# Completion semaphores for the dense-feature and folded-weight loads that feed the top MLP of a two-pass DLRM tower

A Trainium2 kernel in raw Bass, reviewed for correctness before it was run.

## The reference

~~~python
import numpy as np
import jax
import jax.numpy as jnp
def _softmax(x, axis=-1):
    return jax.nn.softmax(x, axis=axis)
def _gelu(x):
    return jax.nn.gelu(x, approximate=True)
def _silu(x):
    return jax.nn.silu(x)
def _sigmoid(x):
    return jax.nn.sigmoid(x)
def _layernorm(x, axis=-1, eps=1e-05):
    m = jnp.mean(x, axis=axis, keepdims=True)
    v = jnp.var(x, axis=axis, keepdims=True)
    return (x - m) / jnp.sqrt(v + eps)
def _scatter_add(tgt, idx, src, axis=0):
    return tgt.at[idx].add(src)
def _segment_sum(src, seg, n):
    return jax.ops.segment_sum(src, seg, n)
kernel_name = 'mk_dlrm_tower_d1_rec_r8_578936'
def setup_inputs(seed: int=0):
    np.random.seed(seed)
    _w = jnp.asarray
    def _rec_inputs():
        import jax
        import jax.numpy as jnp
        _tk = jax.random.key(seed)
        dense_ctx = jax.random.normal(jax.random.fold_in(_tk, 190), (1024, 16), jnp.float32)
        ids = jnp.stack([jax.random.randint(jax.random.fold_in(_tk, 200 + f), (1024,), 0, v, jnp.int32) for f, v in enumerate([1250, 125000, 12500, 12500, 1250, 1000, 1000, 125000, 1000, 125000, 12500, 1250, 1250, 1250, 1000, 12500, 1000, 1250, 1250, 1250, 1000, 1250, 1000, 1000, 12500, 1000, 1250, 12500, 1000, 1250, 1000, 1000])], axis=1)
        tbl_0 = 0.05 * jax.random.normal(jax.random.fold_in(_tk, 500 + 0), (1250, 64), jnp.float32)
        tbl_1 = 0.05 * jax.random.normal(jax.random.fold_in(_tk, 500 + 1), (125000, 64), jnp.float32)
        tbl_2 = 0.05 * jax.random.normal(jax.random.fold_in(_tk, 500 + 2), (12500, 64), jnp.float32)
        tbl_3 = 0.05 * jax.random.normal(jax.random.fold_in(_tk, 500 + 3), (12500, 64), jnp.float32)
        tbl_4 = 0.05 * jax.random.normal(jax.random.fold_in(_tk, 500 + 4), (1250, 64), jnp.float32)
        tbl_5 = 0.05 * jax.random.normal(jax.random.fold_in(_tk, 500 + 5), (1000, 64), jnp.float32)
        tbl_6 = 0.05 * jax.random.normal(jax.random.fold_in(_tk, 500 + 6), (1000, 64), jnp.float32)
        tbl_7 = 0.05 * jax.random.normal(jax.random.fold_in(_tk, 500 + 7), (125000, 64), jnp.float32)
        tbl_8 = 0.05 * jax.random.normal(jax.random.fold_in(_tk, 500 + 8), (1000, 64), jnp.float32)
        tbl_9 = 0.05 * jax.random.normal(jax.random.fold_in(_tk, 500 + 9), (125000, 64), jnp.float32)
        tbl_10 = 0.05 * jax.random.normal(jax.random.fold_in(_tk, 500 + 10), (12500, 64), jnp.float32)
        tbl_11 = 0.05 * jax.random.normal(jax.random.fold_in(_tk, 500 + 11), (1250, 64), jnp.float32)
        tbl_12 = 0.05 * jax.random.normal(jax.random.fold_in(_tk, 500 + 12), (1250, 64), jnp.float32)
        tbl_13 = 0.05 * jax.random.normal(jax.random.fold_in(_tk, 500 + 13), (1250, 64), jnp.float32)
        tbl_14 = 0.05 * jax.random.normal(jax.random.fold_in(_tk, 500 + 14), (1000, 64), jnp.float32)
        tbl_15 = 0.05 * jax.random.normal(jax.random.fold_in(_tk, 500 + 15), (12500, 64), jnp.float32)
        tbl_16 = 0.05 * jax.random.normal(jax.random.fold_in(_tk, 500 + 16), (1000, 64), jnp.float32)
        tbl_17 = 0.05 * jax.random.normal(jax.random.fold_in(_tk, 500 + 17), (1250, 64), jnp.float32)
        tbl_18 = 0.05 * jax.random.normal(jax.random.fold_in(_tk, 500 + 18), (1250, 64), jnp.float32)
        tbl_19 = 0.05 * jax.random.normal(jax.random.fold_in(_tk, 500 + 19), (1250, 64), jnp.float32)
        tbl_20 = 0.05 * jax.random.normal(jax.random.fold_in(_tk, 500 + 20), (1000, 64), jnp.float32)
        tbl_21 = 0.05 * jax.random.normal(jax.random.fold_in(_tk, 500 + 21), (1250, 64), jnp.float32)
        tbl_22 = 0.05 * jax.random.normal(jax.random.fold_in(_tk, 500 + 22), (1000, 64), jnp.float32)
        tbl_23 = 0.05 * jax.random.normal(jax.random.fold_in(_tk, 500 + 23), (1000, 64), jnp.float32)
        tbl_24 = 0.05 * jax.random.normal(jax.random.fold_in(_tk, 500 + 24), (12500, 64), jnp.float32)
        tbl_25 = 0.05 * jax.random.normal(jax.random.fold_in(_tk, 500 + 25), (1000, 64), jnp.float32)
        tbl_26 = 0.05 * jax.random.normal(jax.random.fold_in(_tk, 500 + 26), (1250, 64), jnp.float32)
        tbl_27 = 0.05 * jax.random.normal(jax.random.fold_in(_tk, 500 + 27), (12500, 64), jnp.float32)
        tbl_28 = 0.05 * jax.random.normal(jax.random.fold_in(_tk, 500 + 28), (1000, 64), jnp.float32)
        tbl_29 = 0.05 * jax.random.normal(jax.random.fold_in(_tk, 500 + 29), (1250, 64), jnp.float32)
        tbl_30 = 0.05 * jax.random.normal(jax.random.fold_in(_tk, 500 + 30), (1000, 64), jnp.float32)
        tbl_31 = 0.05 * jax.random.normal(jax.random.fold_in(_tk, 500 + 31), (1000, 64), jnp.float32)
        _rk = jax.random.fold_in(_tk, 7)
        W_top1 = 0.0606339 * jax.random.normal(jax.random.fold_in(_tk, 801), (272, 512), jnp.float32)
        W_top2 = 0.0441942 * jax.random.normal(jax.random.fold_in(_tk, 802), (512, 256), jnp.float32)
        W_top3 = 0.0625 * jax.random.normal(jax.random.fold_in(_tk, 803), (256, 1), jnp.float32)
        b_top1 = jnp.zeros((512,), jnp.float32)
        b_top2 = jnp.zeros((256,), jnp.float32)
        return (dense_ctx, ids, tbl_0, tbl_1, tbl_2, tbl_3, tbl_4, tbl_5, tbl_6, tbl_7, tbl_8, tbl_9, tbl_10, tbl_11, tbl_12, tbl_13, tbl_14, tbl_15, tbl_16, tbl_17, tbl_18, tbl_19, tbl_20, tbl_21, tbl_22, tbl_23, tbl_24, tbl_25, tbl_26, tbl_27, tbl_28, tbl_29, tbl_30, tbl_31, W_top1, b_top1, W_top2, b_top2, W_top3)
    dense_ctx, ids, tbl_0, tbl_1, tbl_2, tbl_3, tbl_4, tbl_5, tbl_6, tbl_7, tbl_8, tbl_9, tbl_10, tbl_11, tbl_12, tbl_13, tbl_14, tbl_15, tbl_16, tbl_17, tbl_18, tbl_19, tbl_20, tbl_21, tbl_22, tbl_23, tbl_24, tbl_25, tbl_26, tbl_27, tbl_28, tbl_29, tbl_30, tbl_31, W_top1, b_top1, W_top2, b_top2, W_top3 = _rec_inputs()
    def _L0_rec_setup():
        import jax, jax.numpy as jnp
        import numpy as np
        EMB_DIM = 64
        NUM_FIELDS = 32
        NUM_PAIRS = NUM_FIELDS * (NUM_FIELDS - 1) // 2
        D1 = 256
        BATCH = 256
        key = jax.random.key(seed)
        k1, k2, k3 = jax.random.split(key, 3)
        feat_emb = jax.random.normal(k1, (BATCH, NUM_FIELDS, EMB_DIM), dtype=jnp.float32)
        lim_k = float(np.sqrt(6.0 / (EMB_DIM + EMB_DIM)))
        kernel = jax.random.uniform(k2, (EMB_DIM, NUM_PAIRS, EMB_DIM), minval=-lim_k, maxval=lim_k, dtype=jnp.float32)
        lim_w = float(np.sqrt(6.0 / (NUM_PAIRS + D1)))
        W = jax.random.uniform(k3, (D1, NUM_PAIRS), minval=-lim_w, maxval=lim_w, dtype=jnp.float32)
        b = jnp.zeros((D1,), dtype=jnp.float32)
        return {'feat_emb': feat_emb, 'kernel': kernel, 'W': W, 'b': b}
    _L0_rec_all = _L0_rec_setup()
    _L0_rec_in = {k: v for k, v in _L0_rec_all.items() if k in ('kernel', 'W', 'b')}
    del _L0_rec_all
    return {'dense_ctx': dense_ctx, 'ids': ids, 'tbl_0': tbl_0, 'tbl_1': tbl_1, 'tbl_2': tbl_2, 'tbl_3': tbl_3, 'tbl_4': tbl_4, 'tbl_5': tbl_5, 'tbl_6': tbl_6, 'tbl_7': tbl_7, 'tbl_8': tbl_8, 'tbl_9': tbl_9, 'tbl_10': tbl_10, 'tbl_11': tbl_11, 'tbl_12': tbl_12, 'tbl_13': tbl_13, 'tbl_14': tbl_14, 'tbl_15': tbl_15, 'tbl_16': tbl_16, 'tbl_17': tbl_17, 'tbl_18': tbl_18, 'tbl_19': tbl_19, 'tbl_20': tbl_20, 'tbl_21': tbl_21, 'tbl_22': tbl_22, 'tbl_23': tbl_23, 'tbl_24': tbl_24, 'tbl_25': tbl_25, 'tbl_26': tbl_26, 'tbl_27': tbl_27, 'tbl_28': tbl_28, 'tbl_29': tbl_29, 'tbl_30': tbl_30, 'tbl_31': tbl_31, 'W_top1': W_top1, 'b_top1': b_top1, 'W_top2': W_top2, 'b_top2': b_top2, 'W_top3': W_top3, 'L0_rec_kernel': _L0_rec_in['kernel'], 'L0_rec_W': _L0_rec_in['W'], 'L0_rec_b': _L0_rec_in['b']}
def reference(dense_ctx, ids, tbl_0, tbl_1, tbl_2, tbl_3, tbl_4, tbl_5, tbl_6, tbl_7, tbl_8, tbl_9, tbl_10, tbl_11, tbl_12, tbl_13, tbl_14, tbl_15, tbl_16, tbl_17, tbl_18, tbl_19, tbl_20, tbl_21, tbl_22, tbl_23, tbl_24, tbl_25, tbl_26, tbl_27, tbl_28, tbl_29, tbl_30, tbl_31, W_top1, b_top1, W_top2, b_top2, W_top3, L0_rec_kernel, L0_rec_W, L0_rec_b):
    import jax
    import jax.numpy as jnp
    def _L0_rec_ref(feat_emb, kernel, W, b):
        import jax, jax.numpy as jnp
        import numpy as np
        EMB_DIM = 64
        NUM_FIELDS = 32
        NUM_PAIRS = NUM_FIELDS * (NUM_FIELDS - 1) // 2
        D1 = 256
        BATCH = 256
        num_fields = feat_emb.shape[1]
        rows, cols = np.triu_indices(num_fields, k=1)
        p = feat_emb[:, rows, :]
        q = feat_emb[:, cols, :]
        pij = jnp.einsum('bpe,dpe,bpd->bp', p, kernel, q)
        return pij @ W.T + b
    e = jnp.stack([tbl_0[ids[:, 0]], tbl_1[ids[:, 1]], tbl_2[ids[:, 2]], tbl_3[ids[:, 3]], tbl_4[ids[:, 4]], tbl_5[ids[:, 5]], tbl_6[ids[:, 6]], tbl_7[ids[:, 7]], tbl_8[ids[:, 8]], tbl_9[ids[:, 9]], tbl_10[ids[:, 10]], tbl_11[ids[:, 11]], tbl_12[ids[:, 12]], tbl_13[ids[:, 13]], tbl_14[ids[:, 14]], tbl_15[ids[:, 15]], tbl_16[ids[:, 16]], tbl_17[ids[:, 17]], tbl_18[ids[:, 18]], tbl_19[ids[:, 19]], tbl_20[ids[:, 20]], tbl_21[ids[:, 21]], tbl_22[ids[:, 22]], tbl_23[ids[:, 23]], tbl_24[ids[:, 24]], tbl_25[ids[:, 25]], tbl_26[ids[:, 26]], tbl_27[ids[:, 27]], tbl_28[ids[:, 28]], tbl_29[ids[:, 29]], tbl_30[ids[:, 30]], tbl_31[ids[:, 31]]], axis=1)
    z = _L0_rec_ref(e, L0_rec_kernel, L0_rec_W, L0_rec_b)
    z = z.reshape(z.shape[0], -1)
    h = jnp.concatenate([z, dense_ctx], axis=1)
    h = jnp.maximum(h @ W_top1 + b_top1, 0.0)
    h = jnp.maximum(h @ W_top2 + b_top2, 0.0)
    y = h @ W_top3
    return y
_drawn_inputs = setup_inputs
def setup_inputs(seed=0):
    import zlib
    import numpy as np
    out = dict(_drawn_inputs(seed))
    spreads = {'b_top1': (0.0, 0.1), 'b_top2': (0.0, 0.1), 'L0_rec_b': (0.0, 0.1)}
    factors = {'tbl_0': 3.415,
     'tbl_1': 3.217,
     'tbl_2': 3.405,
     'tbl_3': 3.231,
     'tbl_4': 3.594,
     'tbl_5': 3.265,
     'tbl_6': 3.116,
     'tbl_7': 3.077,
     'tbl_8': 3.344,
     'tbl_9': 2.946,
     'tbl_10': 3.409,
     'tbl_11': 3.097,
     'tbl_12': 3.148,
     'tbl_13': 3.492,
     'tbl_14': 3.197,
     'tbl_15': 3.256,
     'tbl_16': 3.382,
     'tbl_17': 3.08,
     'tbl_18': 3.412,
     'tbl_19': 2.936,
     'tbl_20': 3.023,
     'tbl_21': 3.476,
     'tbl_22': 3.531,
     'tbl_23': 3.113,
     'tbl_24': 3.219,
     'tbl_25': 3.124,
     'tbl_26': 3.24,
     'tbl_27': 3.385,
     'tbl_28': 3.569,
     'tbl_29': 3.36,
     'tbl_30': 3.25,
     'tbl_31': 3.29}
    for name, (base, spread) in spreads.items():
        noise = np.random.default_rng([zlib.crc32(name.encode()), seed]).standard_normal(out[name].shape)
        drawn = base * np.exp(spread * noise) if base else spread * noise
        out[name] = jnp.asarray(drawn.astype(out[name].dtype))
    for name, factor in factors.items():
        out[name] = (out[name] * factor).astype(out[name].dtype)
    return out
~~~

## The kernel before

This version failed with a semaphore race:

~~~text
SemaphoreRace: SP (I-410) increments semaphore 131:dense_in from 256 to 272 and is not ordered after PE (I-3426)'s wait for it >= 256, which can be met by SP (I-194) (incremented it to 16), SP (I-195) (incremented it to 32), SP (I-196) (incremented it to 48), SP (I-197) (incremented it to 64), SP (I-198) (incremented it to 80), SP (I-199) (incremented it to 96), SP (I-200) (incremented it to 112), SP (I-201) (incremented it to 128), SP (I-303) (incremented it to 144), SP (I-304) (incremented it to 160), SP (I-305) (incremented it to 176), SP (I-306) (incremented it to 192), SP (I-307) (incremented it to 208), SP (I-308) (incremented it to 224), SP (I-309) (incremented it to 240), SP (I-310) (incremented it to 256) and also by SP (I-195) (incremented it to 32), SP (I-196) (incremented it to 48), SP (I-197) (incremented it to 64), SP (I-198) (incremented it to 80), SP (I-199) (incremented it to 96), SP (I-200) (incremented it to 112), SP (I-201) (incremented it to 128), SP (I-303) (incremented it to 144), SP (I-304) (incremented it to 160), SP (I-305) (incremented it to 176), SP (I-306) (incremented it to 192), SP (I-307) (incremented it to 208), SP (I-308) (incremented it to 224), SP (I-309) (incremented it to 240), SP (I-310) (incremented it to 256) and this update: on hardware t [cut]
~~~

~~~python
import numpy as np
import concourse.bass as bass
from concourse import mybir
from contextlib import ExitStack
F32 = mybir.dt.float32
F32R = mybir.dt.float32r
I32 = mybir.dt.int32
ALU = mybir.AluOpType
ACT = mybir.ActivationFunctionType
FIELDS, DIM, BATCH, DENSE = 32, 64, 1024, 16
P = 128
ROWS = 512
PASSES = BATCH // ROWS
BT = ROWS // P
BLOCKS = FIELDS // 2
NBLOCKS = PASSES * BLOCKS
UNITS = BLOCKS * BLOCKS
STEPS = UNITS // 2
NSTEPS = PASSES * STEPS
QUADS = STEPS // 2
NQUADS = PASSES * QUADS
CHUNK = 16
CHUNKS = UNITS // CHUNK
QUAD_UNITS = 4
KSLOTS = 8
BUFS = 3
AHEAD = 2
K_AHEAD = 3
XSLOTS = 6
EARLY = 8
Q_UNITS = 64
QUARTERS = UNITS // Q_UNITS
Q_QUADS = Q_UNITS // QUAD_UNITS
C_OUT, H1, H2 = 256, 512, 256
PAIR_ROWS = QUARTERS * P
def pass_units():
    units = []
    for n in range(BLOCKS):
        if n % 2:
            units += [(2 * n - 1, n - 1), (2 * n + 1, n)]
        for m in range(n):
            units += [(2 * n + 1, m), (2 * n, m)]
    return units
PASS_UNITS = pass_units()
def unit_pairs(unit):
    j, m = unit
    return [(i, j) if i < j else None for i in (2 * m, 2 * m + 1)]
def pij_row(w, half):
    q, v = w // Q_UNITS, w % Q_UNITS
    return P * q + 32 * (v % 4) + 2 * (v // 4) + half
FREE_ROWS = [divmod(pij_row(2 * s, 1), P) for s in range(STEPS) if unit_pairs(PASS_UNITS[2 * s])[1] is None]
assert 2 * len(FREE_ROWS) == DENSE
def quad_block(k):
    units = PASS_UNITS[QUAD_UNITS * (k % QUADS):QUAD_UNITS * (k % QUADS + 1)]
    return k // QUADS * BLOCKS + max(j // 2 for j, _ in units)
def block_places():
    first, last = {}, {}
    for k in range(NQUADS):
        for j, _ in PASS_UNITS[QUAD_UNITS * (k % QUADS):QUAD_UNITS * (k % QUADS + 1)]:
            b = k // QUADS * BLOCKS + j // 2
            first.setdefault(b, k)
            last[b] = k
    places = {1: 0}
    for b in range(AHEAD, NBLOCKS):
        places[b] = places[b - 1] + 3
        if b < BLOCKS:
            places[b] = min(places[b], max(b - 1, first[b] - 1))
        while places[b] % Q_QUADS >= Q_QUADS - 2 and places[b] > places[b - 1] + 1:
            places[b] -= 1
        if b >= XSLOTS:
            places[b] = max(places[b], last[b - XSLOTS] + 1)
        assert places[b] <= first[b]
    return {b: places[b] for b in range(AHEAD, NBLOCKS)}
BLOCK_PLACES = block_places()
assert len(set(BLOCK_PLACES.values())) == len(BLOCK_PLACES)
BLOCK_AT = {k: b for b, k in BLOCK_PLACES.items()}
STARTUP = [("k", 0), ("k", 1), ("x", 0), ("k", 2), ("x", 1)]
CHUNK_AT = {CHUNK // QUAD_UNITS * (c - K_AHEAD): c for c in range(K_AHEAD, CHUNKS)}
def build(nc, dense_t, ids, tables, w_pair, b_pair, w1, b1, w2, b2, w3, kraw, ident_in, sel_in, out):
    k_scratch = nc.dram_tensor("k_split", (CHUNKS, 2, 2, DIM, 1024), F32, kind="Internal").ap()
    ctx = ExitStack()
    with ctx:
        def sb(name, shape, dt=F32):
            return ctx.enter_context(nc.sbuf_tensor(name, shape, dt))
        def sem(name):
            return ctx.enter_context(nc.semaphore(name))
        xt = sb("xt", [P, NBLOCKS * ROWS])
        xr = sb("xr", [P, XSLOTS, 2, 2, ROWS], F32R)
        gathered = [sb(f"gathered{i}", [P, BT, P]) for i in range(2)]
        xsplit = [sb(f"xsplit{i}", [P, 2, ROWS], F32R) for i in range(2)]
        kslot = [sb(f"kslot{i}", [P, QUAD_UNITS, P], F32R) for i in range(KSLOTS)]
        ksplit = [sb(f"ksplit{i}", [P, 2, 1024]) for i in range(2)]
        prod = sb("prod", [P, 4, 2, ROWS])
        pij_sb = [sb(f"pij{p}", [P, QUARTERS, ROWS]) for p in range(PASSES)]
        w_eff = sb("w_eff", [P, QUARTERS, H1])
        b_eff = sb("b_eff", [P, H1 // P])
        b1_sb = sb("b1_sb", [P, H1 // P])
        bp_sb = sb("bp_sb", [P, C_OUT // P])
        ident = sb("ident", [P, P])
        sel = sb("sel", [P, 62])
        idx = sb("idx", [P, BATCH // P, FIELDS], I32)
        def part_of(start, rows, cols):
            return xt[0:rows, start:start + cols], start + cols
        second = BLOCKS * ROWS
        wp_sb, at = part_of(second, P, 2 * PAIR_ROWS)
        w1_sb, at = part_of(at, P, 2 * H1)
        wp_sb = wp_sb.rearrange("p (c n) -> p c n", c=2)
        w1_sb = w1_sb.rearrange("p (c n) -> p c n", c=2)
        assert at <= second + 4 * ROWS
        w2_sb, at = part_of(0, P, 4 * H2)
        w2_sb = w2_sb.rearrange("p (c n) -> p c n", c=4)
        w3_sb, at = part_of(at, P, 2)
        b2_sb, at = part_of(at, P, 2)
        TOWER_LOADS = 3
        h1_sb = [xt[:, second + 4 * p * ROWS:second + 4 * (p + 1) * ROWS].rearrange("p (c n) -> p c n", c=4)
                 for p in range(PASSES)]
        h2_sb = [xt[:, second + (8 + 2 * p) * ROWS:second + (10 + 2 * p) * ROWS].rearrange("p (c n) -> p c n", c=2)
                 for p in range(PASSES)]
        y_sb = ksplit[0][0:1, 0, 0:BATCH]
        t_ps = ctx.enter_context(nc.psum_tensor("t_ps", [P, BUFS, 2, ROWS], F32))
        acc = ctx.enter_context(nc.psum_tensor("acc", [P, ROWS], F32))
        tp = ctx.enter_context(nc.psum_tensor("tp", [P, ROWS], F32))
        banks = [t_ps[:, i // 2, i % 2, :] for i in range(2 * BUFS)]
        consts_in = sem("consts_in")
        idx_in = sem("idx_in")
        w_in = sem("w_in")
        block_in = [sem(f"block_in{i}") for i in range(2)]
        transposed = sem("transposed")
        x_hi_done = sem("x_hi_done")
        x_lo_done = sem("x_lo_done")
        x_odd_ready = sem("x_odd_ready")
        x_even_early = sem("x_even_early")
        x_even_ready = sem("x_even_ready")
        kraw_in = [sem(f"kraw_in{i}") for i in range(2)]
        k_hi_done = sem("k_hi_done")
        k_lo_done = sem("k_lo_done")
        k_stored = [sem(f"k_stored{i}") for i in range(2)]
        kslot_in = [sem(f"kslot_in{i}") for i in range(KSLOTS)]
        t_ready = sem("t_ready")
        prod_ready = sem("prod_ready")
        summed = sem("summed")
        pij_ready = sem("pij_ready")
        w_eff_mm = sem("w_eff_mm")
        w_eff_done = sem("w_eff_done")
        dense_in = sem("dense_in")
        tower_in = sem("tower_in")
        mm_done = sem("mm_done")
        act_done = sem("act_done")
        out_done = sem("out_done")
        block = ctx.enter_context(nc.Block())
        @block.sync
        def _(sp):
            def load_raw(c):
                sp.dma_start(ksplit[c % 2][:, 1, :], kraw[c, :, :]).then_inc(kraw_in[c % 2], 16)
            def store_split(c):
                sp.wait_ge(k_lo_done, c + 1)
                for a in range(2):
                    sp.dma_start(k_scratch[c, a, :, :, :].rearrange("s d x -> d s x"),
                                 ksplit[c % 2][64 * a:64 * a + 64, :, :]).then_inc(k_stored[c % 2], 16)
            def load_next_raw(c):
                sp.wait_ge(k_stored[c % 2], 32 * (c // 2 + 1))
                if c + 2 < CHUNKS:
                    load_raw(c + 2)
            def load_slot(k):
                c, v = k % QUADS * QUAD_UNITS // CHUNK, k * QUAD_UNITS % CHUNK
                src = k_scratch[c, v // 8, :, :, P * (v % 8):P * (v % 8 + QUAD_UNITS)]
                sp.dma_start(kslot[k % KSLOTS][:].rearrange("p u n -> p (u n)").bitcast(F32),
                             src.rearrange("s d x -> (s d) x")).then_inc(kslot_in[k % KSLOTS], 16)
            def load_dense(p):
                sp.wait_ge(pij_ready, QUARTERS * (p + 1))
                for i, (q, r) in enumerate(FREE_ROWS):
                    sp.dma_start(pij_sb[p][r:r + 33:32, q, :],
                                 dense_t[2 * i:2 * i + 2, p * ROWS:(p + 1) * ROWS]).then_inc(dense_in, 16)
            sp.dma_start(idx[:], ids.rearrange("(t p) f -> p t f", p=P)).then_inc(idx_in, 16)
            load_raw(0)
            load_raw(1)
            sp.dma_start(ident[:], ident_in).then_inc(consts_in, 16)
            sp.dma_start(sel[:], sel_in).then_inc(consts_in, 16)
            for dst, src in ((wp_sb, w_pair.rearrange("(c p) n -> p c n", p=P)),
                             (w1_sb, w1[0:C_OUT, :].rearrange("(c p) n -> p c n", p=P)),
                             (bp_sb[:], b_pair), (b1_sb[:], b1)):
                sp.dma_start(dst, src).then_inc(w_in, 16)
            for c in range(K_AHEAD):
                store_split(c)
                load_next_raw(c)
                if c < 2:
                    for k in range(CHUNK // QUAD_UNITS * c, CHUNK // QUAD_UNITS * (c + 1)):
                        load_slot(k)
            for k in range(NQUADS):
                if k in CHUNK_AT:
                    store_split(CHUNK_AT[k])
                if k - 2 in CHUNK_AT:
                    load_next_raw(CHUNK_AT[k - 2])
                if k + KSLOTS < NQUADS:
                    sp.wait_ge(t_ready, 2 * k + 2)
                    load_slot(k + KSLOTS)
                if k == 2 * Q_QUADS:
                    sp.wait_ge(w_eff_done, 1)
                    for i, (q, r) in enumerate(FREE_ROWS):
                        sp.dma_start(w_eff[r:r + 33:32, q, :],
                                     w1[C_OUT + 2 * i:C_OUT + 2 * i + 2, :]).then_inc(dense_in, 16)
                if k == QUADS + 6:
                    load_dense(0)
                if k == QUADS + 4:
                    sp.wait_ge(prod_ready, STEPS)
                    for dst, src in ((w2_sb, w2.rearrange("(c p) n -> p c n", p=P)), (w3_sb, w3), (b2_sb, b2)):
                        sp.dma_start(dst, src).then_inc(tower_in, 16)
            load_dense(PASSES - 1)
            sp.wait_ge(act_done, PASSES * (4 + 2 + 1))
            sp.dma_start(out, y_sb).then_inc(out_done, 16)
            sp.wait_ge(out_done, 16)
        @block.gpsimd
        def _(pool):
            pool.wait_ge(idx_in, 16)
            for b in range(NBLOCKS):
                p, n = b // BLOCKS, b % BLOCKS
                if b >= 2:
                    pool.wait_ge(transposed, b - 1)
                for t in range(BT):
                    for half in range(2):
                        f = 2 * n + half
                        pool.indirect_dma_start(
                            out=gathered[b % 2][:, t, DIM * half:DIM * (half + 1)], out_offset=None,
                            in_=tables[f],
                            in_offset=bass.IndirectOffsetOnAxis(ap=idx[:, p * BT + t, f:f + 1], axis=0),
                        ).then_inc(block_in[b % 2], 16)
        @block.tensor
        def _(pe):
            def transpose_block(b):
                pe.wait_ge(block_in[b % 2], P * (b // 2 + 1))
                if b:
                    pe.wait_ge(x_hi_done, b)
                for t in range(BT):
                    mm = pe.transpose(tp[:, t * P:(t + 1) * P], gathered[b % 2][:, t, :], ident[:])
                mm.then_inc(transposed, 1)
            def fold_weights(quarters):
                for m in quarters:
                    for c in range(2):
                        pe.matmul(banks[m], wp_sb[:, c, P * m:P * (m + 1)], w1_sb[:, c, :],
                                  start=(c == 0), stop=(c == 1))
            def fold_bias():
                for m in range(H1 // P):
                    for c in range(2):
                        mm = pe.matmul(banks[4][:, m:m + 1], w1_sb[:, c, P * m:P * (m + 1)], bp_sb[:, c:c + 1],
                                       start=(c == 0), stop=(c == 1))
                mm.then_inc(w_eff_mm, 1)
            seen = {}
            def products(k):
                pe.wait_ge(kslot_in[k % KSLOTS], 16 * (k // KSLOTS + 1))
                for s in (2 * k, 2 * k + 1):
                    if s % 2 or s < 2 * BUFS:
                        if s >= BUFS:
                            pe.wait_ge(prod_ready, s - BUFS + 1)
                    for h in range(2):
                        w = 2 * s + h
                        j, m = PASS_UNITS[w % UNITS]
                        b = w // UNITS * BLOCKS + j // 2
                        if b > seen.get(j % 2, -1):
                            seen[j % 2] = b
                            if j % 2:
                                pe.wait_ge(x_odd_ready, b + 1)
                            elif b < EARLY:
                                pe.wait_ge(x_even_early, b + 1)
                            else:
                                pe.wait_ge(x_even_ready, b - EARLY + 1)
                        for part in range(2):
                            mm = pe.matmul(t_ps[:, s % BUFS, h, :], kslot[k % KSLOTS][:, w % QUAD_UNITS, :],
                                           xr[:, b % XSLOTS, j % 2, part, :], start=(part == 0), stop=(part == 1))
                    mm.then_inc(t_ready, 1)
            def sum_over_e(k):
                c = k % (Q_UNITS // QUAD_UNITS)
                if k and c == 0:
                    pe.wait_ge(pij_ready, k * QUAD_UNITS // Q_UNITS)
                pe.wait_ge(prod_ready, 2 * k + 2)
                for g in range(QUAD_UNITS):
                    mm = pe.matmul(acc[32 * g:32 * g + 32, :], sel[:, 30 - 2 * c:62 - 2 * c],
                                   prod[:, 2 * (k % 2) + g // 2, g % 2, :],
                                   start=(c == 0), stop=(c == Q_UNITS // QUAD_UNITS - 1))
                mm.then_inc(summed, 1)
            pe.wait_ge(consts_in, 32)
            pe.wait_ge(w_in, 64)
            fold_weights(range(0, 3))
            transpose_block(0)
            fold_weights(range(3, QUARTERS))
            fold_bias()
            transpose_block(1)
            pe.wait_ge(w_eff_done, 1)
            for k in range(NQUADS):
                if k in BLOCK_AT:
                    transpose_block(BLOCK_AT[k])
                products(k)
                if k:
                    sum_over_e(k - 1)
            sum_over_e(NQUADS - 1)
            count = [0]
            def layer_bank(terms):
                n = count[0]
                count[0] += 1
                if n >= len(banks):
                    pe.wait_ge(act_done, n - len(banks) + 1)
                for k, (w, x) in enumerate(terms):
                    mm = pe.matmul(banks[n % len(banks)], w, x, start=(k == 0), stop=(k == len(terms) - 1))
                mm.then_inc(mm_done, 1)
            pe.wait_ge(tower_in, 16 * TOWER_LOADS)
            for p in range(PASSES):
                pe.wait_ge(pij_ready, QUARTERS * (p + 1))
                pe.wait_ge(dense_in, 16 * len(FREE_ROWS) * (p + 2))
                for m in range(4):
                    layer_bank([(w_eff[:, c, P * m:P * (m + 1)], pij_sb[p][:, c, :]) for c in range(QUARTERS)])
            for p in range(PASSES):
                pe.wait_ge(act_done, 4 * p + 4)
                for m in range(2):
                    layer_bank([(w2_sb[:, c, P * m:P * (m + 1)], h1_sb[p][:, c, :]) for c in range(4)])
            pe.wait_ge(act_done, PASSES * (4 + 2))
            for c in range(2):
                for p in range(PASSES):
                    mm = pe.matmul(banks[p][32 * p:32 * p + 1, :], w3_sb[:, c:c + 1], h2_sb[p][:, c, :],
                                   start=(c == 0), stop=(c == 1))
            mm.then_inc(mm_done, 1)
        @block.vector
        def _(dve):
            def split_k(c):
                dve.wait_ge(k_hi_done, c + 1)
                nc.vector.tensor_tensor(ksplit[c % 2][:, 1, :].bitcast(F32R), ksplit[c % 2][:, 1, :],
                                        ksplit[c % 2][:, 0, :], ALU.subtract).then_inc(k_lo_done, 1)
            def split_x(b):
                dve.wait_ge(x_hi_done, b + 1)
                nc.vector.tensor_tensor(xsplit[b % 2][:, 1, :], xt[:, b * ROWS:(b + 1) * ROWS],
                                        xsplit[b % 2][:, 0, :].bitcast(F32), ALU.subtract).then_inc(x_lo_done, 1)
                if b < EARLY:
                    dve.wait_ge(x_lo_done, b + 1)
                    for half in range(2):
                        last = nc.vector.tensor_copy(xr[64 * half:64 * half + 64, b % XSLOTS, 0, :, :],
                                                     xsplit[b % 2][0:64, :, :].bitcast(F32))
                    last.then_inc(x_even_early, 1)
            def multiply(s):
                first, m0 = s // STEPS * BLOCKS, PASS_UNITS[2 * s % UNITS][1]
                m1 = PASS_UNITS[2 * s % UNITS + 1][1]
                start = (first + m0) * ROWS
                if m0 == m1:
                    x = xt[:, start:start + ROWS].unsqueeze(1).to_broadcast([P, 2, ROWS])
                else:
                    x = xt[:, start:start + 2 * ROWS].rearrange("p (h n) -> p h n", h=2)
                dve.wait_ge(t_ready, s + 1)
                if s % 2 == 0 and s >= 4:
                    dve.wait_ge(summed, s // 2 - 1)
                nc.vector.tensor_tensor(prod[:, s % 4, :, :], t_ps[:, s % BUFS, :, :], x, ALU.mult)\
                  .then_inc(prod_ready, 1)
            for kind, n in STARTUP:
                split_x(n) if kind == "x" else split_k(n)
            for k in range(NQUADS):
                b = BLOCK_AT.get(k)
                if b is not None and b < EARLY:
                    split_x(b)
                multiply(2 * k)
                if b is not None and b >= EARLY:
                    split_x(b)
                multiply(2 * k + 1)
                if k in CHUNK_AT:
                    split_k(CHUNK_AT[k])
        @block.scalar
        def _(act):
            def copy(dst, src):
                return nc.scalar.activation(dst, src, ACT.Copy)
            def round_k(c):
                act.wait_ge(kraw_in[c % 2], 16 * (c // 2 + 1))
                copy(ksplit[c % 2][:, 0, :].bitcast(F32R), ksplit[c % 2][:, 1, :]).then_inc(k_hi_done, 1)
            def prepare_x(b):
                act.wait_ge(transposed, b + 1)
                if b == BLOCKS:
                    act.wait_ge(w_eff_mm, 1)
                if b - 2 in range(EARLY):
                    act.wait_ge(x_even_early, b - 1)
                copy(xsplit[b % 2][:, 0, :], tp[:])
                copy(xt[:, b * ROWS:(b + 1) * ROWS], tp[:]).then_inc(x_hi_done, 1)
                act.wait_ge(x_lo_done, b + 1)
                for f in (1, 0) if b >= EARLY else (1,):
                    for half in range(2):
                        last = copy(xr[64 * half:64 * half + 64, b % XSLOTS, f, :, :],
                                    xsplit[b % 2][64 * f:64 * f + 64, :, :].bitcast(F32))
                    last.then_inc(x_odd_ready if f else x_even_ready, 1)
            for kind, n in STARTUP:
                prepare_x(n) if kind == "x" else round_k(n)
                if (kind, n) == ("x", 0):
                    act.wait_ge(w_eff_mm, 1)
                    for m in range(QUARTERS):
                        copy(w_eff[:, m, :], banks[m])
                    for m in range(H1 // P):
                        last = nc.scalar.activation(b_eff[:, m:m + 1], banks[4][:, m:m + 1], ACT.Identity,
                                                    bias=b1_sb[:, m:m + 1])
                    last.then_inc(w_eff_done, 1)
            for k in range(NQUADS):
                if k in CHUNK_AT:
                    round_k(CHUNK_AT[k])
                if k in BLOCK_AT:
                    prepare_x(BLOCK_AT[k])
                if QUAD_UNITS * (k + 1) % Q_UNITS == 0:
                    q = QUAD_UNITS * k // Q_UNITS
                    act.wait_ge(summed, k + 1)
                    copy(pij_sb[q // QUARTERS][:, q % QUARTERS, :], acc[:]).then_inc(pij_ready, 1)
            count = [0]
            def finish(dst, bias):
                n = count[0]
                count[0] += 1
                act.wait_ge(mm_done, n + 1)
                nc.scalar.activation(dst, banks[n % len(banks)], ACT.Relu, bias=bias).then_inc(act_done, 1)
            act.wait_ge(w_eff_done, 1)
            act.wait_ge(tower_in, 16 * TOWER_LOADS)
            for p in range(PASSES):
                for m in range(4):
                    finish(h1_sb[p][:, m, :], b_eff[:, m:m + 1])
            for p in range(PASSES):
                for m in range(2):
                    finish(h2_sb[p][:, m, :], b2_sb[:, m:m + 1])
            act.wait_ge(mm_done, PASSES * (4 + 2) + 1)
            for p in range(PASSES):
                copy(y_sb[:, p * ROWS:(p + 1) * ROWS], banks[p][32 * p:32 * p + 1, :]).then_inc(act_done, 1)
def lay_out(inputs):
    a = {k: np.asarray(v) for k, v in inputs.items()}
    rows, cols = np.triu_indices(FIELDS, k=1)
    number = {(int(i), int(j)): p for p, (i, j) in enumerate(zip(rows, cols))}
    k_in, w_in = a["L0_rec_kernel"], a["L0_rec_W"]
    kraw = np.zeros((CHUNKS, 2, DIM, CHUNK // 2, 2, DIM), k_in.dtype)
    w_pair = np.zeros((C_OUT, PAIR_ROWS), w_in.dtype)
    for w, unit in enumerate(PASS_UNITS):
        c, v = w // CHUNK, w % CHUNK
        for half, pair in enumerate(unit_pairs(unit)):
            if pair is not None:
                kraw[c, v // 8, :, v % 8, half, :] = k_in[:, number[pair], :]
                w_pair[:, pij_row(w, half)] = w_in[:, number[pair]]
    sel = np.zeros((P, 62), np.float32)
    sel[0:64, 30] = 1.0
    sel[64:128, 31] = 1.0
    def columns(x):
        return np.ascontiguousarray(x.reshape(-1, P).T)
    return {
        "dense_t": np.ascontiguousarray(a["dense_ctx"].T), "ids": a["ids"],
        **{f"tbl_{f}": a[f"tbl_{f}"] for f in range(FIELDS)},
        "w_pair": w_pair, "b_pair": columns(a["L0_rec_b"]),
        "w1": a["W_top1"], "b1": columns(a["b_top1"]), "w2": a["W_top2"], "b2": columns(a["b_top2"]),
        "w3": columns(a["W_top3"]), "kraw": kraw.reshape(CHUNKS, P, 1024),
        "ident": np.eye(P, dtype=np.float32), "sel": sel,
    }
def kernel(**inputs):
    import concourse.bacc as bacc
    from concourse.bass_utils import run_bass_kernel_spmd
    arrays = {f"{k}_dram": np.ascontiguousarray(v) for k, v in lay_out(inputs).items()}
    nc = bacc.Bacc("TRN2", target_bir_lowering=False, num_devices=1)
    d = {k[:-5]: nc.dram_tensor(k, v.shape, mybir.dt.from_np(v.dtype), kind="ExternalInput").ap()
         for k, v in arrays.items()}
    out = nc.dram_tensor("y_dram", (1, BATCH), F32, kind="ExternalOutput").ap()
    build(nc, d["dense_t"], d["ids"], [d[f"tbl_{f}"] for f in range(FIELDS)], d["w_pair"], d["b_pair"], d["w1"],
          d["b1"], d["w2"], d["b2"], d["w3"], d["kraw"], d["ident"], d["sel"], out)
    r = run_bass_kernel_spmd(nc, [arrays], core_ids=[0])
    return np.asarray(r.results[0]["y_dram"]).reshape(BATCH, 1)
~~~

## The change

The kernel gathers embeddings, forms the pairwise bilinear products in two passes of 512 rows, and runs a three-layer tower on weights folded ahead of time. Dense features and their W_top1 rows are loaded by DMA into pair rows that no field pair uses. This version gives the folded-weight load and each pass's dense load a semaphore of its own. Each PE wait then asks for the full count of exactly one group of loads.

~~~diff
--- before.py
+++ after.py
@@ -141,9 +141,10 @@
         summed = sem("summed")
         pij_ready = sem("pij_ready")
         w_eff_mm = sem("w_eff_mm")
         w_eff_done = sem("w_eff_done")
-        dense_in = sem("dense_in")
+        w_eff_in = sem("w_eff_in")
+        dense_in = [sem(f"dense_in{p}") for p in range(PASSES)]
         tower_in = sem("tower_in")
         mm_done = sem("mm_done")
         act_done = sem("act_done")
         out_done = sem("out_done")
@@ -169,9 +170,9 @@
             def load_dense(p):
                 sp.wait_ge(pij_ready, QUARTERS * (p + 1))
                 for i, (q, r) in enumerate(FREE_ROWS):
                     sp.dma_start(pij_sb[p][r:r + 33:32, q, :],
-                                 dense_t[2 * i:2 * i + 2, p * ROWS:(p + 1) * ROWS]).then_inc(dense_in, 16)
+                                 dense_t[2 * i:2 * i + 2, p * ROWS:(p + 1) * ROWS]).then_inc(dense_in[p], 16)
             sp.dma_start(idx[:], ids.rearrange("(t p) f -> p t f", p=P)).then_inc(idx_in, 16)
             load_raw(0)
             load_raw(1)
             sp.dma_start(ident[:], ident_in).then_inc(consts_in, 16)
@@ -197,9 +198,9 @@
                 if k == 2 * Q_QUADS:
                     sp.wait_ge(w_eff_done, 1)
                     for i, (q, r) in enumerate(FREE_ROWS):
                         sp.dma_start(w_eff[r:r + 33:32, q, :],
-                                     w1[C_OUT + 2 * i:C_OUT + 2 * i + 2, :]).then_inc(dense_in, 16)
+                                     w1[C_OUT + 2 * i:C_OUT + 2 * i + 2, :]).then_inc(w_eff_in, 16)
                 if k == QUADS + 6:
                     load_dense(0)
                 if k == QUADS + 4:
                     sp.wait_ge(prod_ready, STEPS)
@@ -301,11 +302,12 @@
                 for k, (w, x) in enumerate(terms):
                     mm = pe.matmul(banks[n % len(banks)], w, x, start=(k == 0), stop=(k == len(terms) - 1))
                 mm.then_inc(mm_done, 1)
             pe.wait_ge(tower_in, 16 * TOWER_LOADS)
+            pe.wait_ge(w_eff_in, 16 * len(FREE_ROWS))
             for p in range(PASSES):
                 pe.wait_ge(pij_ready, QUARTERS * (p + 1))
-                pe.wait_ge(dense_in, 16 * len(FREE_ROWS) * (p + 2))
+                pe.wait_ge(dense_in[p], 16 * len(FREE_ROWS))
                 for m in range(4):
                     layer_bank([(w_eff[:, c, P * m:P * (m + 1)], pij_sb[p][:, c, :]) for c in range(QUARTERS)])
             for p in range(PASSES):
                 pe.wait_ge(act_done, 4 * p + 4)
~~~

## The check

The check is the build for the chip, then a run in the instruction-level simulator with its race detector on. The run must end, and the outputs must be finite and agree with the reference within bounds. The ways it can end:

A. it passes
B. a data race: two accesses to the same memory (SBUF, PSUM or DRAM) that nothing orders, a PSUM bank conflict among them
C. a semaphore race: a wait that different increments can meet, or an increment or clear that is not ordered with a wait and can change what the wait sees
D. deadlock or hang: instructions wait on each other for ever, whether the build finds the cycle, the simulator stops, or the run times out
E. NaN or inf turns up in an output or on the way
F. wrong values: finite, but they differ from the reference by more than the check allows
G. a read of memory that was never written or still holds another tile's data, or an access out of bounds
H. the build refuses the kernel: no space, an operand or instruction that the hardware rules do not allow, or a check of the builder such as low-precision accumulation
I. the chip stops the program with an error

## The review, before the run

**The changed semaphores.** `FREE_ROWS` has 8 entries, because `assert 2 * len(FREE_ROWS) == DENSE` with DENSE = 16. Each of the three groups therefore posts 8 × 16 = 128.
- `w_eff_in`: eight increments at `k == 2 * Q_QUADS`, and one PE wait for `16 * len(FREE_ROWS)` = 128.
- `dense_in[0]`: incremented only by `load_dense(0)` at k = 70, and waited on at 128 in the p = 0 trip.
- `dense_in[1]`: incremented only by `load_dense(1)` after the loop, and waited on at 128 in the p = 1 trip.

Every wait equals its semaphore's final total, so no later DMA can stand in for an earlier one. The old fault was that pass 1's loads could help meet pass 0's wait for 256. That is gone, and no use of the old scalar name remains.

**Other DMA semaphores.**
- `tower_in` (48), `w_in` (64) and `consts_in` (32) are waited on at their totals.
- `block_in` gets 8 × 16 = 128 per block. Its next round follows `pool.wait_ge(transposed, b - 1)`.
- `kslot_in` is refilled only after `sp.wait_ge(t_ready, 2 * k + 2)`.
- `kraw_in` is refilled only after the `k_stored` wait. `k_stored` gets 32 per chunk and SP waits on it before the next store of that parity.

**Data behind the changed waits.** `load_dense(p)` waits for `pij_ready` ≥ 4(p+1), so ACT's copies come before the DMA overwrites. PE reads after both `pij_ready` and `dense_in[p]`. The `w_eff` rows are overwritten after `w_eff_done` and read after `w_eff_in`.

**Tower banks.** This code lies beyond the point of the earlier failure, so it deserves the least trust.
- Layer 1 uses n = 0..7 over six banks. n = 6 waits for `act_done` ≥ 1 and n = 7 for ≥ 2, which are the previous readers of banks 0 and 1.
- Layer 2 uses n = 8..11 on banks 2..5 with waits of 3..6, again the right readers. The waits for 4 and 8 cover h1.
- The last layer waits for 12, then writes banks 0 and 1. Its two groups interleave, but they sit in different banks, so neither start clears the other's written bits.
- `mm_done` ends at 13, which ACT awaits. `act_done` ends at 14, which SP awaits.
- The first tower matmul follows `prod_ready` ≥ 256, so DVE has left `t_ps`.

**Reused SBUF.**
- h1 and h2 lie over xt blocks 16..27. ACT writes them after `mm_done`, which follows the last multiply.
- `w2_sb`, `w3_sb` and `b2_sb` lie over blocks 0..2 and load after `prod_ready` ≥ 128, the end of pass 0.
- `y_sb` lies in `ksplit[0]`. The last store from it, chunk 14, is waited on at k = 46, and later slot loads and tower loads carry that order to ACT.

**Indices.**
- `pij_row` gives 32·(v%4) + 2·(v//4) + half. `sum_over_e` writes row 32g + 2c + half with v = 4c + g, so they agree.
- Diagonal units come in adjacent pairs at even positions, since each n adds 2n units and odd n adds two more. The slice `r:r + 33:32` therefore names exactly the two empty rows.
- `w_pair` is zero on those rows, and they are replaced by W_top1 rows 256 + 2i and 257 + 2i against dense columns 2i and 2i + 1.
- Steps with `m0 != m1` have m1 = m0 + 1, as the contiguous xt slice requires.
- K and x indices match the einsum: q_j contracts over d, and p_i multiplies over e.

**Numerics.** K and x are both split into high and low F32R parts and all cross terms are summed. The tower matmuls are fp32. `b_eff` folds `b_pair` through W_top1 and adds b1. All 128 rows of `acc` are written before ACT copies them.

**Deadlock and build.** The earlier run reached `load_dense(1)`, which needs all eight quarters, so the main pipeline makes progress. Every new wait is met by DMAs that SP issues without depending on the waiting PE instruction. The only additions to the build are two semaphores.

Chances: A 88%, B 3%, C 3%, D 1%, E 0.5%, F 3%, G 0.5%, H 0.5%, I 0.5%.

Forecast: A

## The result

The version passed the check.

## Why

**The change under test.** The earlier run stopped because `dense_in` received three groups of loads. Its message lists PE's wait for 256 and an SP increment from 256 to 272 that nothing ordered after that wait. With eight loads of 16 per group, 272 is the first load of `load_dense(1)`.

Nothing held that load back until PE's wait was met. `load_dense(1)` waits for `pij_ready` ≥ 8, which rests on PE sums that stand before the tower's waits in PE's order. A `load_dense(1)` increment could then replace a missing one from `load_dense(0)`, and PE would read a row that had not landed.

Now each group has its own semaphore:
- `w_eff_in` receives 128 and PE waits for 128.
- `dense_in[0]` and `dense_in[1]` each receive 128, and `pe.wait_ge(dense_in[p], 16 * len(FREE_ROWS))` asks for 128.

Each wait needs every increment its semaphore will ever get. Keeping the factor `(p + 2)` would have asked for 256 and 384 from semaphores that stop at 128, and PE would have hung. Posting the `w_eff` loads to `dense_in[0]` and waiting there for 128 would have brought a race back, since either group could then help meet the wait; a wait for their joint total of 256 would not. None of these was run.

**The separate wait for `w_eff`.** `pe.wait_ge(w_eff_in, 16 * len(FREE_ROWS))` is kept although `tower_in` is posted by later loads from the same SP queue. The Trainium skill's "DMA: Bandwidth & Descriptors" says that completion is not FIFO per issuing engine. Without this line no wait would ask for the `w_eff_in` count (not run).

**Overwritten rows.** ACT writes `w_eff` and `pij_sb` first. SP waits on `w_eff_done` and on `pij_ready` before its DMAs replace the free rows. `r:r + 33:32` names rows r and r + 32, which are the second halves of two adjacent diagonal units and carry no pair.

**PSUM slots in the main loop.** `products` has no explicit wait for even s ≥ 6. Step s reuses the slot of step s − 3, so it needs `prod_ready` ≥ s − 2. In the previous trip `sum_over_e(k - 2)` waited for 2(k − 2) + 2 = 2k − 2 = s − 2. Moving that sum to after `products(k)` would have removed the cover (not run).

**Four open sums in one bank.** `acc[32 * g:32 * g + 32, :]` keeps four accumulation groups open in a single bank. Each has its own 32-partition quadrant. "PSUM — Partial Sum Buffer" in the Trainium skill says that groups in different quadrants are independent, so a `start` in one does not clear another.

**The tower.** Twelve layer outputs rotate over six banks. `pe.wait_ge(act_done, n - len(banks) + 1)` names the previous reader of each bank. The last layer waits for 12, `mm_done` ends at 13 and `act_done` at 14, which are the values awaited.

**What the evidence does not settle.** There is one pass and no run with a part left out. The earlier message shows the pipeline reaching `load_dense(1)`, but shows nothing of the tower's results. The pass gives no error margin for the split F32R products.

## On a chip

The simulator pass leaves open whether the split F32R products keep the same accuracy on a chip and whether DMA timings there expose an ordering the run did not exercise. The completion counts themselves agree with the skill's DMA page, which says that only the full 16 per DMA means the data has landed. Nothing shown ran on a chip.

## The review in hindsight

The forecast was right. The deciding step was counting all three load groups and finding that "Every wait equals its semaphore's final total, so no later DMA can stand in for an earlier one." The review then went past the repaired place to the tower banks, reused SBUF and final counts, which the earlier failure had not cleared.

It had at least two gaps. It did not examine the omitted `prod_ready` wait for even steps, which is safe because `sum_over_e` of the previous trip waits for exactly the needed value. It also checked that all rows of `acc` are written without saying why four accumulation groups may be open in one bank. Both places hold, but the review closed neither with a line. Its argument against deadlock leaned on the earlier run reaching `load_dense(1)`, which the increment to 272 supports.

## What to carry to other kernels

When several DMA groups share a semaphore and a wait stands between them, check whether a later group can be issued before that wait is met. If it can, give each group its own semaphore and make each wait equal its full total. After such a split, recompute every wait from the new totals and make sure each group still has a wait before its reader. Order on one DMA queue alone does not replace that wait.
